# A change to a kernel

A Trainium2 kernel in raw Bass. Each change is traced through the code before it is run; then its result is given, and at the end why.

## The inputs

From the reference program:

~~~python
kernel_name = 'mk_adaln_attn_ffn_d1_seqx_r8_8a01f5'
~~~

The reference program's inputs, by name, type and shape:

~~~text
x: float32 [64, 32, 512]
itok_B_0_15: int32 [64]
itok_B_0_7: int32 [64]
L0_cond_weights: float32 [16, 32, 32]
L0_attn_Wq: float32 [512, 512]
L0_attn_Wk: float32 [128, 512]
L0_attn_Wv: float32 [128, 512]
L0_attn_Wo: float32 [512, 512]
L0_cond2_W: float32 [512, 512]
L0_cond2_Wr: float32 [8, 512]
L0_cond2_A: float32 [8, 16, 512]
L0_cond2_B: float32 [8, 512, 16]
L0_ffn_W: float32 [512, 512]
L0_ffn_bias: float32 [512]
L0_ffn_A: float32 [16, 16, 512]
L0_ffn_Bf: float32 [16, 512, 16]
L0_ffn_coeffs: float32 [16]
L0_ffn_scales: float32 [16]
~~~

## The kernel

This version passes the check below. Parts that the changes do not touch are left out, as marked.

~~~python
from contextlib import ExitStack
import concourse.bass as bass
from concourse import mybir
import numpy as np
P = 128
NSEQ, S, D = 64, 32, 512
SEQ_PER_TILE = P // S
TILES = NSEQ // SEQ_PER_TILE
PAIRS = TILES // 2
SLOTS = 2 * SEQ_PER_TILE
HKV, REP, HD = 8, 4, 16
C = D // P
QKV = D + 2 * HKV * HD
E2, R2 = 8, 16
EF = 16
ROUT = E2 * R2 + E2
FW = ROUT + D
HALF = FW // 2
OUT_A = HALF - ROUT
LANG_BIAS = 5.0
SCALING = 2.0
MASKED = -1.0e30
GATE_STEPS = 13
F32 = mybir.dt.float32
F32R = mybir.dt.float32r
I32 = mybir.dt.int32
U32 = mybir.dt.uint32
ALU = mybir.AluOpType
ACT = mybir.ActivationFunctionType
AX = mybir.AxisListType
K_COS, K_SIN, K_MASK, K_IOTA, K_ID = 0, HD, 2 * HD, 2 * HD + S, 2 * HD + S + E2
K_ALL = K_ID + P
LOOP_FROM, LOOP_TO = 2, PAIRS - 2
def program(nc, x, xT, cond, lang, wcond, wqkv, wo, w2, a2r, b2, wf, af, bf, coeffs, scales, bias, consts, out):
    x_t = x.rearrange("(n b) c f -> n (b c) f", b=SEQ_PER_TILE)
# ... lines 36 to 38 left out
    with ctx:
        def sb(name, shape, dt=F32):
            return ctx.enter_context(nc.sbuf_tensor(name, shape, dt))
        def pb(name, shape):
            return ctx.enter_context(nc.psum_tensor(name, shape, F32))
        def sem(name):
            return ctx.enter_context(nc.semaphore(name))
        def pair_of(name, shape):
            return sb(name + "_hi", shape, F32R), sb(name + "_lo", shape, F32R)
# ... lines 48 to 50 left out
        mask = const[:, K_MASK:K_MASK + S]
        iota = const[:, K_IOTA:K_IOTA + E2]
        ident = const[:, K_ID:K_ID + P]
        cond_sb = sb("cond_sb", [1, NSEQ], I32)
        wqkv_raw = sb("wqkv_raw", [P, C, QKV])
        wqkv_hi, wqkv_lo = pair_of("wqkv", [P, C, QKV])
        wo_raw = sb("wo_raw", [P, C, D])
        wo_hi, wo_lo = pair_of("wo", [P, C, D])
        w2_sb = sb("w2_sb", [P, C, D])
        wf_sb = sb("wf_sb", [P, C, D])
        wfull = sb("wfull", [P, C, D])
        a2r_sb = sb("a2r_sb", [P, C, ROUT])
        b2_sb = sb("b2_sb", [P, C, E2 * R2])
        af_sb = sb("af_sb", [P, 2, D])
        bf_sb = sb("bf_sb", [P, 2, D])
# ... lines 66 to 78 left out
        QT = sb("QT", [P, 2, SEQ_PER_TILE, REP, S])
        Kbd = sb("Kbd", [P, 2, HKV, P])
        Vbd = sb("Vbd", [P, 2, SEQ_PER_TILE, 2, 64])
        v_dram = nc.dram_tensor("v_scratch", [2, P, P], F32).ap()
# ... lines 83 to 86 left out
        PTs = sb("PTs", [P, 2, 2, P])
        oT_hi, oT_lo = pair_of("oT", [P, REP, 2, SEQ_PER_TILE, S])
        xres = sb("xres", [P, C, 2 * P])
        x1 = sb("x1", [P, C, 2 * P])
        x1_hi, x1_lo = pair_of("x1T", [P, C, 2 * P])
        ids = sb("ids", [P, 2], I32)
        lbias = sb("lbias", [P, E2])
        logits = sb("logits", [P, E2])
        top8 = sb("top8", [P, E2])
        idx8 = sb("idx8", [P, E2], U32)
        idxf = sb("idxf", [P, 2])
        gs = sb("gs", [P, 8])
        g_a = sb("g_a", [P, E2])
        gates = sb("gates", [P, E2])
        gh = sb("gh", [P, E2 * R2])
        ghT_hi, ghT_lo = pair_of("ghT", [P, P])
        y = sb("y", [P, 2, D])
        b_mix = pb("b_mix", [P, 512])
        b_qkv = pb("b_qkv", [P, 1024])
        b_out0 = pb("b_out0", [P, 512])
        b_out1 = pb("b_out1", [P, 512])
        b_s = pb("b_s", [P, 512])
        b_pt = pb("b_pt", [P, 512])
        b_o = pb("b_o", [P, 512])
        b_out = [b_out0, b_out1]
        names = """const_in cond_in wqkv_in wo_in prep_in bias_in zeroed wqkv_h wqkv_l wo_h wo_l
            scaled wprod wfull_sb fused_sb fused_h fused_l a2r_h a2r_l
            mixed hT_h hT_l q_done kv_done rope_terms roped v_out qT kT qT_sb kT_sb
            scored masked maxed shifted expd summed inverted normed pT pT_sb pv oT_h oT_l
            wo_done x1_sum x1_h x1_l fin gate_steps gate_exp gated ghT ghT_h ghT_l fin2 y_sb
            xres_in ids_in sp_passed"""
        sm = {n: sem(n) for n in names.split()}
# ... lines 119 to 124 left out
        def steps(engine, body):
            for i in range(-2, LOOP_FROM):
                body(i, i)
            with engine.Fori(LOOP_FROM, LOOP_TO) as i:
                body(i, LOOP_FROM)
            for i in range(LOOP_TO, PAIRS + 2):
                body(i, i)
        def pair(k):
            return 0 <= k < PAIRS
        block = ctx.enter_context(nc.Block())
        @block.sync
        def _(sp):
# ... lines 137 to 140 left out
            def settled():
                sp.wait_ge(sm["cond_in"], 16)
            def load_x(n, t):
                settled()
                sp.dma_start(xt[:, t, :], x_t[2 * n + t]).then_inc(x_in[t], 16)
                for b in range(SEQ_PER_TILE):
                    at = 8 * n + 4 * t + b
                    which = sp.value_load(cond_sb[0:1, bass.ds(at, 1)], min_val=0, max_val=15)
                    sp.dma_start(wbd[S * b:S * b + S, t, S * b:S * b + S],
                                 wcond[bass.ds(which, 1)].rearrange("a c d -> (a c) d")).then_inc(w_in[t], 16)
            def spread_v(t):
                src = v_dram[t].rearrange("(k b) (h g d) -> k (b h) g d", b=SEQ_PER_TILE, h=2, g=4)
                for g in range(4):
                    dst = Vbd[S * g:S * g + S, t, :, :, HD * g:HD * g + HD]
                    sp.dma_start(dst.rearrange("p b h d -> p (b h) d"), src[:, :, g, :]).then_inc(v_in[t], 16)
            def passed():
                sp.sem_inc(sm["sp_passed"], 1)
            def v_to_dram(n, k, t):
                sp.wait_ge(sm["v_out"], 2 * n + t + 1)
                if k > 0:
                    passed()
                    sp.wait_ge(v_in[t], 64 * n)
                sp.dma_start(v_dram[t].rearrange("(k b) c -> b k c", b=SEQ_PER_TILE),
                             vst[:, t, :]).then_inc(v_scr[t], 16)
            def spread_k(n, k, t):
                sp.wait_ge(sm["kT_sb"], 2 * n + t + 1)
                for g in range(HKV):
                    r = slice(HD * g, HD * g + HD)
                    sp.dma_start(Kbd[r, t, g, :], kst[r, t, :]).then_inc(k_in[t], 16)
            def body(i, k):
                if pair(k + 2):
                    if k > -2:
                        sp.wait_ge(sm["mixed"], 2 * (i + 1) + 1)
                    load_x(i + 2, 0)
                if pair(k - 1):
                    if k > 1:
                        sp.wait_ge(sm["gated"], 2 * (i - 2) + 2)
                    settled()
                    sp.dma_start(ids[:, :], lang[i - 1]).then_inc(sm["ids_in"], 16)
                if pair(k):
                    sp.wait_ge(v_scr[1], 16 * (i + 1))
                    if k > 0:
                        passed()
                        sp.wait_ge(sm["pv"], 8 * i)
                    spread_v(1)
                if pair(k - 2):
                    sp.wait_ge(sm["y_sb"], 2 * (2 * (i - 2) + 2))
                    settled()
                    sp.dma_start(out_t[2 * (i - 2) + 1], y[:, 1, :]).then_inc(stored[1], 16)
                if pair(k + 1):
                    v_to_dram(i + 1, k + 1, 0)
                if pair(k + 2):
                    if k > -2:
                        sp.wait_ge(sm["mixed"], 2 * (i + 1) + 2)
                    load_x(i + 2, 1)
                if pair(k + 1):
                    spread_k(i + 1, k + 1, 0)
                if pair(k):
                    if k > 0:
                        sp.wait_ge(sm["x1_sum"], 2 * (i - 1) + 2)
                    settled()
                    sp.dma_start(xres[:, :, :], xT_p[:, :, bass.ds(i * (2 * P), 2 * P)]).then_inc(sm["xres_in"], 16)
                if pair(k + 1):
                    sp.wait_ge(v_scr[0], 16 * (i + 2))
                    if k >= 0:
                        passed()
                        sp.wait_ge(sm["pv"], 8 * i + 4)
                    spread_v(0)
                    v_to_dram(i + 1, k + 1, 1)
                if pair(k - 1):
                    sp.wait_ge(sm["y_sb"], 2 * (2 * (i - 1) + 1))
                    settled()
                    sp.dma_start(out_t[2 * (i - 1)], y[:, 0, :]).then_inc(stored[0], 16)
                if pair(k + 1):
                    spread_k(i + 1, k + 1, 1)
# ... lines 216 to 220 left out
        def _(pool):
            nc.gpsimd.memset(wbd[:, :, :], 0.0).then_inc(sm["zeroed"], 1)
            nc.gpsimd.memset(Kbd[:, :, :, :], 0.0).then_inc(sm["zeroed"], 1)
            nc.gpsimd.memset(Vbd[:, :, :, :, :], 0.0).then_inc(sm["zeroed"], 1)
            def subtract(dst, full, high, signal):
                nc.gpsimd.tensor_tensor(dst, full, high.bitcast(F32), ALU.subtract).then_inc(signal, 1)
            def shift(i, s):
                pool.wait_ge(sm["maxed"], 8 * i + s + 1)
                m = rowmax[:, s % 2, :].unsqueeze(2).broadcast_to([P, HKV, S])
                nc.gpsimd.tensor_tensor(att[:, s % 4], att[:, s % 4], m, ALU.subtract).then_inc(sm["shifted"], 1)
            def normalise(i, s):
                pool.wait_ge(sm["inverted"], 8 * i + s + 1)
                r = rowinv[:, s % 2, :].unsqueeze(2).broadcast_to([P, HKV, S])
                nc.gpsimd.tensor_tensor(att[:, s % 4], att[:, s % 4], r, ALU.mult).then_inc(sm["normed"], 1)
            def rope_sum(n, t):
                pool.wait_ge(sm["rope_terms"], 3 * (2 * n + t) + 3)
                nc.gpsimd.tensor_tensor(qk[:, :, :], rope_cos[:, :, :], rope_sin[:, :, :],
                                        ALU.add).then_inc(sm["roped"], 1)
            def x1_low(p, h):
                pool.wait_ge(sm["x1_h"], 2 * p + h + 1)
                subtract(x1_lo[:, 2 * h:2 * h + 2, :], x1[:, 2 * h:2 * h + 2, :],
                         x1_hi[:, 2 * h:2 * h + 2, :], sm["x1_l"])
            def fused_low(m):
                pool.wait_ge(sm["fused_h"], m + 1)
                if m < C:
                    subtract(fw_lo[:, m, ROUT:FW], fused[:, m % 2, :], fw_hi[:, m, ROUT:FW], sm["fused_l"])
                else:
                    subtract(bc_lo[:, :], fused[:, m % 2, :], bc_hi[:, :], sm["fused_l"])
            def body(i, k):
                for s in range(SLOTS):
                    if pair(k):
                        shift(i, s)
                    if s == 2 and pair(k + 1):
                        rope_sum(i + 1, 0)
                    if s == 7 and pair(k + 1):
                        rope_sum(i + 1, 1)
                    if s == 3 and pair(k - 1):
                        x1_low(i - 1, 0)
                    if pair(k):
                        normalise(i, s)
                    if s == 3 and pair(k - 1):
                        x1_low(i - 1, 1)
                    if k == 0 and s == 0:
                        pool.wait_ge(sm["wo_h"], 1)
                        subtract(wo_lo[:, :, :], wo_raw[:, :, :], wo_hi[:, :, :], sm["wo_l"])
                        pool.wait_ge(sm["a2r_h"], 1)
                        subtract(fw_lo[:, :, 0:ROUT], a2r_sb[:, :, :], fw_hi[:, :, 0:ROUT], sm["a2r_l"])
                    if k == 0 and 4 <= s:
                        fused_low(s - 4)
                if k == 0:
                    fused_low(C)
            steps(pool, body)
        @block.scalar
        def _(act):
# ... lines 275 to 277 left out
            for dst, src in ((af_sb[:, :, :], af), (bf_sb[:, :, :], bf), (wf_sb[:, :, :], wf),
                             (w2_sb[:, :, :], w2), (b2_sb[:, :, :], b2), (a2r_sb[:, :, :], a2r),
                             (cw[:, 0, :], coeffs), (cw[:, 1, :], scales)):
                act.dma_start(dst, src).then_inc(sm["prep_in"], 16)
            act.dma_start(bias_sb[:, :], bias.rearrange("(a n) -> a n", a=1).broadcast_to([P, D])
                          ).then_inc(sm["bias_in"], 16)
            act.wait_ge(sm["wqkv_in"], 32)
            for c in range(C):
                nc.scalar.copy(wqkv_hi[:, c, :], wqkv_raw[:, c, :]).then_inc(sm["wqkv_h"], 1)
            def mix_high(n, t):
                act.wait_ge(sm["mixed"], 2 * n + t + 1)
                nc.scalar.copy(hT_hi[:, t].rearrange("p c n -> p (c n)"), b_mix[:, :]).then_inc(sm["hT_h"], 1)
            def value_copy(n, k, t):
                act.wait_ge(sm["kv_done"], 2 * n + t + 1)
                if k > 0:
                    act.wait_ge(v_scr[t], 16 * n)
                nc.scalar.copy(vst[:, t, :], b_qkv[:, D + P:D + 2 * P]).then_inc(sm["v_out"], 1)
            def qk_copy(n, k, t):
                act.wait_ge(sm["qT"], 2 * n + t + 1)
                src = b_qkv[:, 0:D].rearrange("p (r b s) -> p b r s", r=REP, b=SEQ_PER_TILE)
                nc.scalar.copy(QT[:, t], src).then_inc(sm["qT_sb"], 1)
                act.wait_ge(sm["kT"], 2 * n + t + 1)
                if k > 0:
                    act.wait_ge(k_in[t], 128 * n)
                nc.scalar.copy(kst[:, t, :], b_qkv[:, D:D + P]).then_inc(sm["kT_sb"], 1)
            def probs_T_copy(i, k, s):
                act.wait_ge(sm["pT"], 8 * i + s + 1)
                if k > 0 or s >= 2:
                    act.wait_ge(sm["pv"], 8 * i + s - 1)
                nc.scalar.copy(PTs[:, s % 2].rearrange("p h n -> p (h n)"), b_pt[:, 0:2 * P]).then_inc(sm["pT_sb"], 1)
            def exps(i, s):
                act.wait_ge(sm["shifted"], 8 * i + s + 1)
                nc.scalar.activation(att[:, s % 4], att[:, s % 4], ACT.Exp,
                                     scale=float(HD) ** -0.5).then_inc(sm["expd"], 1)
            def o_high(i, t):
                act.wait_ge(sm["pv"], 8 * i + 4 * t + 4)
                src = b_o[:, :].rearrange("p (b r s) -> p r b s", b=SEQ_PER_TILE, r=REP)
                nc.scalar.copy(oT_hi[:, :, t], src).then_inc(sm["oT_h"], 1)
            def x1_high(p, h):
                act.wait_ge(sm["x1_sum"], 2 * p + h + 1)
                nc.scalar.copy(x1_hi[:, 2 * h:2 * h + 2, :], x1[:, 2 * h:2 * h + 2, :]).then_inc(sm["x1_h"], 1)
            def gate_exp(p, t):
                act.wait_ge(sm["gate_steps"], GATE_STEPS * (2 * p + t) + 4)
                nc.scalar.activation(gs[:, 1:2], gs[:, 0:1], ACT.Exp).then_inc(sm["gate_exp"], 1)
            def gh_high(p, t):
                act.wait_ge(sm["ghT"], 2 * p + t + 1)
                nc.scalar.copy(ghT_hi[:, :], b_mix[:, 0:P]).then_inc(sm["ghT_h"], 1)
            def fused_high(m):
                act.wait_ge(sm["fused_sb"], 2 * m + 2 if m < C else 2 * C + 1)
                dst = fw_hi[:, m, ROUT:FW] if m < C else bc_hi[:, :]
                nc.scalar.copy(dst, fused[:, m % 2, :]).then_inc(sm["fused_h"], 1)
            def body(i, k):
                for s in range(SLOTS):
                    if s == 6 and pair(k):
                        o_high(i, 0)
                    if s < 2:
                        if pair(k - 1):
                            probs_T_copy(i - 1, k - 1, SLOTS - 2 + s)
                    elif pair(k):
                        probs_T_copy(i, k, s - 2)
                    if s == 1 and pair(k - 1):
                        o_high(i - 1, 1)
                    if s == 2 and pair(k + 1):
                        mix_high(i + 1, 1)
                    if s == 3 and pair(k + 1):
                        qk_copy(i + 1, k + 1, 0)
                    if s == 3 and pair(k - 1):
                        x1_high(i - 1, 0)
                    if pair(k):
                        exps(i, s)
                    if s == 0 and pair(k - 2):
                        gate_exp(i - 2, 1)
                        gh_high(i - 2, 1)
                    if s == 1 and pair(k + 1):
                        value_copy(i + 1, k + 1, 0)
                    if s == 3 and pair(k - 1):
                        x1_high(i - 1, 1)
                    if s == 5 and pair(k - 1):
                        gate_exp(i - 1, 0)
                    if s == 6:
                        if pair(k + 1):
                            value_copy(i + 1, k + 1, 1)
                        if pair(k - 1):
                            gh_high(i - 1, 0)
                    if s == 7 and pair(k + 2):
                        mix_high(i + 2, 0)
                    if s == 7 and pair(k + 1):
                        qk_copy(i + 1, k + 1, 1)
                    if s == 0 and k == 0:
                        act.wait_ge(sm["wo_in"], 16)
                        nc.scalar.copy(wo_hi[:, :, :], wo_raw[:, :, :]).then_inc(sm["wo_h"], 1)
                        act.wait_ge(sm["prep_in"], 16 * 8)
                        nc.scalar.copy(fw_hi[:, :, 0:ROUT], a2r_sb[:, :, :]).then_inc(sm["a2r_h"], 1)
                    if k == 0 and 4 <= s:
                        fused_high(s - 4)
                if k == 0:
                    fused_high(C)
            steps(act, body)
        @block.vector
        def _(dve):
            def low(dst, full, high, signal):
                nc.vector.tensor_tensor(dst, full, high.bitcast(F32), ALU.subtract).then_inc(signal, 1)
            def mix_low(n, t):
                dve.wait_ge(sm["hT_h"], 2 * n + t + 1)
                low(hT_lo[:, t].rearrange("p c n -> p (c n)"), b_mix[:, :],
                    hT_hi[:, t].rearrange("p c n -> p (c n)"), sm["hT_l"])
            def rope_products(n, k, t):
                dve.wait_ge(sm["q_done"], 2 * n + t + 1)
                dve.wait_ge(sm["v_out"], 2 * n + t + 1)
                if k > 0 or t > 0:
                    dve.wait_ge(sm["roped"], 2 * n + t)
                heads = (D + P) // HD
                q = b_qkv[:, 0:D + P].rearrange("p (h d) -> p h d", d=HD)
                c_out = rope_cos[:, :, :].rearrange("p c (h d) -> p (c h) d", d=HD)
                s_out = rope_sin[:, :, :].rearrange("p c (h d) -> p (c h) d", d=HD)
                half = HD // 2
                nc.vector.tensor_tensor(c_out, q, cos.unsqueeze(1).broadcast_to([P, heads, HD]),
                                        ALU.mult).then_inc(sm["rope_terms"], 1)
                for lo, hi in ((0, half), (half, 0)):
                    nc.vector.tensor_tensor(s_out[:, :, lo:lo + half], q[:, :, hi:hi + half],
                                            sin[:, lo:lo + half].unsqueeze(1).broadcast_to([P, heads, half]),
                                            ALU.mult).then_inc(sm["rope_terms"], 1)
            def mask_and_max(i, k, s):
                dve.wait_ge(sm["scored"], 8 * i + s + 1)
                m = mask.unsqueeze(1).broadcast_to([P, HKV, S])
                nc.vector.tensor_tensor(att[:, s % 4], b_s[:, 0:HKV * S].rearrange("p (g k) -> p g k", g=HKV), m,
                                        ALU.add).then_inc(sm["masked"], 1)
                dve.wait_ge(sm["masked"], 8 * i + s + 1)
                nc.vector.tensor_reduce(rowmax[:, s % 2, :], att[:, s % 4], AX.X, ALU.max).then_inc(sm["maxed"], 1)
            def row_sums(i, s):
                dve.wait_ge(sm["expd"], 8 * i + s + 1)
                nc.vector.tensor_reduce(rowsum[:, s % 2, :], att[:, s % 4], AX.X, ALU.add).then_inc(sm["summed"], 1)
                dve.wait_ge(sm["summed"], 8 * i + s + 1)
                nc.vector.reciprocal(rowinv[:, s % 2, :], rowsum[:, s % 2, :]).then_inc(sm["inverted"], 1)
            def o_low(i, t):
                dve.wait_ge(sm["oT_h"], 2 * i + t + 1)
                src = b_o[:, :].rearrange("p (b r s) -> p r b s", b=SEQ_PER_TILE, r=REP)
                low(oT_lo[:, :, t], src, oT_hi[:, :, t], sm["oT_l"])
            def add_residual(p, h):
                dve.wait_ge(sm["wo_done"], 2 * p + h + 1)
                dve.wait_ge(sm["xres_in"], 16 * (p + 1))
                nc.vector.tensor_tensor(x1[:, 2 * h:2 * h + 2, :], b_out[h][:, :].rearrange("p (c n) -> p c n", c=2),
                                        xres[:, 2 * h:2 * h + 2, :], ALU.add).then_inc(sm["x1_sum"], 1)
            def gating(p, t):
                done = [GATE_STEPS * (2 * p + t)]
                def step(instruction):
                    done[0] = done[0] + 1
                    instruction.then_inc(sm["gate_steps"], 1)
                    dve.wait_ge(sm["gate_steps"], done[0])
                dve.wait_ge(sm["ids_in"], 16 * (p + 1))
                step(nc.vector.tensor_scalar(lbias[:, :], iota, ids[:, t:t + 1], LANG_BIAS, ALU.is_equal, ALU.mult))
                dve.wait_ge(sm["fin"], 2 * p + t + 1)
                step(nc.vector.tensor_tensor(logits[:, :], b_out0[:, E2 * R2:ROUT], lbias[:, :], ALU.add))
                nc.vector.tensor_copy(gs[:, 6:7], logits[:, 0:1])
                step(nc.vector.max(top8[:, :], logits[:, :]))
                nc.vector.tensor_tensor(gs[:, 0:1], top8[:, 1:2], top8[:, 0:1],
                                        ALU.subtract).then_inc(sm["gate_steps"], 1)
                done[0] = done[0] + 1
                step(nc.vector.max_index(idx8[:, :], top8[:, :], logits[:, :]))
                step(nc.vector.tensor_copy(idxf[:, :], idx8[:, 0:2]))
                dve.wait_ge(sm["gate_exp"], 2 * p + t + 1)
                step(nc.vector.tensor_scalar(gs[:, 2:3], gs[:, 1:2], 1.0, None, ALU.add))
                step(nc.vector.reciprocal(gs[:, 3:4], gs[:, 2:3]))
                nc.vector.tensor_scalar(gs[:, 4:5], gs[:, 3:4], SCALING, None, ALU.mult).then_inc(sm["gate_steps"], 1)
                done[0] = done[0] + 1
                step(nc.vector.tensor_scalar(gs[:, 5:6], gs[:, 3:4], gs[:, 1:2], SCALING, ALU.mult, ALU.mult))
                nc.vector.tensor_scalar(g_a[:, :], iota, idxf[:, 0:1], gs[:, 4:5], ALU.is_equal,
                                        ALU.mult).then_inc(sm["gate_steps"], 1)
                done[0] = done[0] + 1
                step(nc.vector.tensor_scalar(top8[:, :], iota, idxf[:, 1:2], gs[:, 5:6], ALU.is_equal, ALU.mult))
                step(nc.vector.tensor_tensor(gates[:, :], g_a[:, :], top8[:, :], ALU.add))
                nc.vector.tensor_tensor(gh[:, :].rearrange("p (e r) -> p e r", e=E2),
                                        b_out0[:, 0:E2 * R2].rearrange("p (e r) -> p e r", e=E2),
                                        gates[:, :].unsqueeze(2).broadcast_to([P, E2, R2]),
                                        ALU.mult).then_inc(sm["gated"], 1)
            def gh_low(p, t):
                dve.wait_ge(sm["ghT_h"], 2 * p + t + 1)
                low(ghT_lo[:, :], b_mix[:, 0:P], ghT_hi[:, :], sm["ghT_l"])
            def finish(p, k, t):
                dve.wait_ge(sm["fin2"], 2 * p + t + 1)
                if k > 0:
                    dve.wait_ge(stored[t], 16 * p)
                nc.vector.tensor_tensor(y[:, t, 0:OUT_A], b_out0[:, ROUT:HALF], bias_sb[:, 0:OUT_A],
                                        ALU.add).then_inc(sm["y_sb"], 1)
                nc.vector.tensor_tensor(y[:, t, OUT_A:D], b_out1[:, 0:HALF], bias_sb[:, OUT_A:D],
                                        ALU.add).then_inc(sm["y_sb"], 1)
            def full_weight(m):
                dve.wait_ge(sm["wprod"], m + 1)
                nc.vector.tensor_tensor(wfull[:, m, :], b_out[m % 2][:, :], wf_sb[:, m, :],
                                        ALU.add).then_inc(sm["wfull_sb"], 1)
            def fused_weight(m):
                dve.wait_ge(sm["wprod"], C + m + 1)
                if m >= 2:
                    dve.wait_ge(sm["fused_l"], m - 1)
                nc.vector.tensor_copy(fused[:, m % 2, :], b_out[m % 2][:, :]).then_inc(sm["fused_sb"], 1)
                if m < C:
                    dve.wait_ge(sm["fused_sb"], 2 * m + 1)
                    block_m = fused[:, m % 2, P * m:P * m + P]
                    nc.vector.tensor_tensor(block_m, block_m, ident, ALU.add).then_inc(sm["fused_sb"], 1)
            def body(i, k):
                for s in range(SLOTS):
                    if s == 7 and pair(k - 1):
                        finish(i - 1, k - 1, 0)
                    if pair(k):
                        mask_and_max(i, k, s)
                    if s == 0 and pair(k - 2):
                        gating(i - 2, 1)
                    if s == 1 and pair(k - 1):
                        o_low(i - 1, 1)
                    if s == 2 and pair(k + 1):
                        rope_products(i + 1, k + 1, 0)
                    if s == 3 and pair(k + 1):
                        mix_low(i + 1, 1)
                    if s == 3 and pair(k - 1):
                        add_residual(i - 1, 0)
                    if s == 6 and pair(k):
                        o_low(i, 0)
                    if s == 7 and pair(k + 1):
                        rope_products(i + 1, k + 1, 1)
                    if pair(k):
                        row_sums(i, s)
                    if s == 0 and pair(k - 2):
                        gh_low(i - 2, 1)
                    if s == 1 and pair(k - 2):
                        finish(i - 2, k - 2, 1)
                    if s == 3 and pair(k - 1):
                        add_residual(i - 1, 1)
                    if s == 5 and pair(k - 1):
                        gating(i - 1, 0)
                    if s == 6 and pair(k - 1):
                        gh_low(i - 1, 0)
                    if s == 7 and pair(k + 2):
                        mix_low(i + 2, 0)
                    if k == 0 and s == 0:
                        dve.wait_ge(sm["prep_in"], 16 * 8)
                        nc.vector.tensor_tensor(cw[:, 2, :], cw[:, 0, :], cw[:, 1, :], ALU.mult).then_inc(sm["scaled"], 1)
                        dve.wait_ge(sm["scaled"], 1)
                        for e in range(2):
                            nc.vector.tensor_scalar(bf_sb[:, e, :], bf_sb[:, e, :], cw[:, 2, e:e + 1], None,
                                                    ALU.mult).then_inc(sm["scaled"], 1)
                    if k == 0 and s in (1, 2):
                        full_weight(2 * s - 2)
                        full_weight(2 * s - 1)
                    if k == 0 and s == 3:
                        fused_weight(0)
                    if k == 0 and s >= 4:
                        fused_weight(s - 3)
# ... lines 525 to 531 left out
        def _(pe):
            def split_product(dst, chunks, first=True, final=True):
                for c, (sh, sl, mh, ml) in enumerate(chunks):
                    for n, (a, b) in enumerate(((sh, mh), (sh, ml), (sl, mh))):
                        last = nc.tensor.matmul(dst, a, b, start=(first and c == 0 and n == 0),
                                                stop=(final and c == len(chunks) - 1 and n == 2))
                return last
            def mix(n, t):
                pe.wait_ge(x_in[t], 16 * (n + 1))
                pe.wait_ge(w_in[t], 64 * (n + 1))
                for c in range(C):
                    last = nc.tensor.matmul(b_mix[:, P * c:P * c + P], xt[:, t, P * c:P * c + P], wbd[:, t, :],
                                            start=True, stop=True)
                last.then_inc(sm["mixed"], 1)
            def project_q(n, k, t, part):
                if part == 0:
                    pe.wait_ge(sm["hT_l"], 2 * n + t + 1)
                    if k > 0 or t > 0:
                        pe.wait_ge(sm["qT_sb"], 2 * n + t)
                chunks = [(hT_hi[:, t, c], hT_lo[:, t, c], wqkv_hi[:, c, 0:D], wqkv_lo[:, c, 0:D])
                          for c in (2 * part, 2 * part + 1)]
                last = split_product(b_qkv[:, 0:D], chunks, part == 0, part == 1)
                if part == 1:
                    last.then_inc(sm["q_done"], 1)
            def project_kv(n, k, t):
                if k > 0 or t > 0:
                    pe.wait_ge(sm["kT_sb"], 2 * n + t)
                split_product(b_qkv[:, D:QKV], [(hT_hi[:, t, c], hT_lo[:, t, c], wqkv_hi[:, c, D:QKV],
                                                 wqkv_lo[:, c, D:QKV]) for c in range(C)]).then_inc(sm["kv_done"], 1)
            def transpose_qk(n, t):
                pe.wait_ge(sm["roped"], 2 * n + t + 1)
                for r in range(REP):
                    last = nc.tensor.transpose(b_qkv[:, P * r:P * r + P], qk[:, r, :], ident)
                last.then_inc(sm["qT"], 1)
                pe.wait_ge(sm["v_out"], 2 * n + t + 1)
                nc.tensor.transpose(b_qkv[:, D:D + P], qk[:, REP, :], ident).then_inc(sm["kT"], 1)
            def scores(i, k, s):
                t, b = s // SEQ_PER_TILE, s % SEQ_PER_TILE
                if b == 0:
                    pe.wait_ge(k_in[t], 128 * (i + 1))
                    pe.wait_ge(sm["qT_sb"], 2 * i + t + 1)
                if k > 0 or s > 0:
                    pe.wait_ge(sm["masked"], 8 * i + s)
                nc.tensor.matmul(b_s[:, 0:HKV * S], QT[:, t, b].rearrange("p r s -> p (r s)"),
                                 Kbd[:, t, :, S * b:S * b + S], start=True, stop=True).then_inc(sm["scored"], 1)
            def probs_T(i, k, s):
                pe.wait_ge(sm["normed"], 8 * i + s + 1)
                if k > 0 or s > 0:
                    pe.wait_ge(sm["pT_sb"], 8 * i + s)
                for h in range(2):
                    last = nc.tensor.transpose(b_pt[:, P * h:P * h + P],
                                               att[:, s % 4, 4 * h:4 * h + 4].rearrange("p g k -> p (g k)"), ident)
                last.then_inc(sm["pT"], 1)
            def values(i, k, s):
                t, b = s // SEQ_PER_TILE, s % SEQ_PER_TILE
                pe.wait_ge(sm["pT_sb"], 8 * i + s + 1)
                if b == 0:
                    pe.wait_ge(v_in[t], 64 * (i + 1))
                    if k > 0 or t > 0:
                        pe.wait_ge(sm["oT_l"], 2 * i + t)
                for h in range(2):
                    last = nc.tensor.matmul(b_o[64 * h:64 * h + 64, P * b:P * b + P], Vbd[:, t, b, h, :],
                                            PTs[:, s % 2, h, :], start=True, stop=True)
                last.then_inc(sm["pv"], 1)
            def output_projection(p, k, h):
                if h == 0:
                    if k > 0:
                        pe.wait_ge(sm["y_sb"], 4 * p)
                    else:
                        pe.wait_ge(sm["fused_sb"], 2 * C + 1)
                        pe.wait_ge(sm["wo_l"], 1)
                    pe.wait_ge(sm["oT_l"], 2 * p + 2)
                for c in (2 * h, 2 * h + 1):
                    o = [(wo_hi[:, r, P * c:P * c + P], wo_lo[:, r, P * c:P * c + P],
                          oT_hi[:, r].rearrange("p t b s -> p (t b s)"), oT_lo[:, r].rearrange("p t b s -> p (t b s)"))
                         for r in range(REP)]
                    last = split_product(b_out[h][:, 256 * (c % 2):256 * (c % 2) + 256], o)
                last.then_inc(sm["wo_done"], 1)
            def output_layers(p, k, t, part):
                if part == 0 and t == 0:
                    pe.wait_ge(sm["x1_l"], 2 * p + 2)
                    if k == 0:
                        pe.wait_ge(sm["fused_l"], C + 1)
                        pe.wait_ge(sm["a2r_l"], 1)
                if part == 0 and t == 1:
                    pe.wait_ge(sm["y_sb"], 2 * (2 * p + 1))
                for c in (2 * part, 2 * part + 1):
                    tok = slice(P * t, P * t + P)
                    for n, (a, b) in enumerate(((x1_hi, fw_hi), (x1_hi, fw_lo), (x1_lo, fw_hi))):
                        for h in range(2):
                            last = nc.tensor.matmul(b_out[h][:, 0:HALF], a[:, c, tok], b[:, c, HALF * h:HALF * h + HALF],
                                                    start=(c == 0 and n == 0), stop=(c == C - 1 and n == 2))
                if part == 1:
                    last.then_inc(sm["fin"], 1)
            def transpose_gated(p, t):
                pe.wait_ge(sm["gated"], 2 * p + t + 1)
                nc.tensor.transpose(b_mix[:, 0:P], gh[:, :], ident).then_inc(sm["ghT"], 1)
            def add_experts(p, t):
                pe.wait_ge(sm["ghT_l"], 2 * p + t + 1)
                for n, (a, b) in enumerate(((ghT_hi, bc_hi), (ghT_hi, bc_lo), (ghT_lo, bc_hi))):
                    nc.tensor.matmul(b_out0[:, ROUT:HALF], a[:, :], b[:, 0:OUT_A], start=False, stop=(n == 2),
                                     skip_group_check=True)
                    last = nc.tensor.matmul(b_out1[:, 0:HALF], a[:, :], b[:, OUT_A:D], start=False, stop=(n == 2),
                                            skip_group_check=True)
                last.then_inc(sm["fin2"], 1)
            def update_product(m):
                if m == 0:
                    pe.wait_ge(sm["prep_in"], 16 * 8)
                    pe.wait_ge(sm["scaled"], 3)
                if m >= 2:
                    pe.wait_ge(sm["wfull_sb"], m - 1)
                for e in range(2):
                    last = nc.tensor.matmul(b_out[m % 2][:, :], af_sb[:, e, P * m:P * m + P], bf_sb[:, e, :],
                                            start=(e == 0), stop=(e == 1))
                last.then_inc(sm["wprod"], 1)
            def fused_product(m):
                pe.wait_ge(sm["wfull_sb"], C)
                if m >= 2:
                    pe.wait_ge(sm["fused_sb"], 2 * (m - 2) + 1)
                for c in range(C):
                    left = w2_sb[:, c, P * m:P * m + P] if m < C else b2_sb[:, c, :]
                    last = nc.tensor.matmul(b_out[m % 2][:, :], left, wfull[:, c, :], start=(c == 0), stop=(c == C - 1))
                last.then_inc(sm["wprod"], 1)
            def body(i, k):
                a_next, a_after, w_now, w_tail = pair(k + 1), pair(k + 2), pair(k - 1), pair(k - 2)
                for s in range(SLOTS):
                    if pair(k):
                        scores(i, k, s)
                    late = pair(k - 1) if s < 2 else pair(k)
                    before = (i - 1, k - 1, SLOTS - 2 + s) if s < 2 else (i, k, s - 2)
                    if late:
                        probs_T(*before)
                    if s == 0:
                        if a_next:
                            project_q(i + 1, k + 1, 0, 0)
                            project_q(i + 1, k + 1, 0, 1)
                        if w_tail:
                            transpose_gated(i - 2, 1)
                    if s == 1:
                        if late:
                            values(*before)
                        if a_next:
                            project_kv(i + 1, k + 1, 0)
                        if w_tail:
                            add_experts(i - 2, 1)
                        if a_next:
                            if w_tail:
                                pe.wait_ge(sm["ghT_l"], 2 * (i - 2) + 2)
                            mix(i + 1, 1)
                        if k == 0:
                            update_product(0)
                            update_product(1)
                    if s == 2:
                        if w_now:
                            output_projection(i - 1, k - 1, 0)
                        if k == 0:
                            update_product(2)
                            update_product(3)
                    if s == 3:
                        if a_next:
                            transpose_qk(i + 1, 0)
                        if w_now:
                            output_projection(i - 1, k - 1, 1)
                        if k == 0:
                            fused_product(0)
                    if s == 4:
                        if a_next:
                            project_q(i + 1, k + 1, 1, 0)
                        if w_now:
                            output_layers(i - 1, k - 1, 0, 0)
                        if k == 0:
                            fused_product(1)
                    if s == 5:
                        if w_now:
                            output_layers(i - 1, k - 1, 0, 1)
                        if a_next:
                            project_q(i + 1, k + 1, 1, 1)
                        if k == 0:
                            fused_product(2)
                    if s == 6:
                        if a_next:
                            project_kv(i + 1, k + 1, 1)
                        if w_now:
                            transpose_gated(i - 1, 0)
                        if k == 0:
                            fused_product(3)
                    if s == 7:
                        if a_after:
                            if w_now:
                                pe.wait_ge(sm["ghT_l"], 2 * (i - 1) + 1)
                            mix(i + 2, 0)
                        if w_now:
                            output_layers(i - 1, k - 1, 1, 0)
                            output_layers(i - 1, k - 1, 1, 1)
                        if k == 0:
                            fused_product(4)
                    if late and s != 1:
                        values(*before)
                    if s == 6 and w_now:
                        add_experts(i - 1, 0)
                    if s == 7 and a_next:
                        transpose_qk(i + 1, 1)
            pe.wait_ge(sm["const_in"], 16)
            pe.wait_ge(sm["wqkv_l"], C)
            steps(pe, body)
_OUT = (NSEQ, S, D)
def kernel(x, itok_B_0_15, itok_B_0_7, L0_cond_weights, L0_attn_Wq, L0_attn_Wk, L0_attn_Wv, L0_attn_Wo,
           L0_cond2_W, L0_cond2_Wr, L0_cond2_A, L0_cond2_B, L0_ffn_W, L0_ffn_bias, L0_ffn_A, L0_ffn_Bf,
           L0_ffn_coeffs, L0_ffn_scales):
    import concourse.bacc as _bacc
    from concourse.bass_utils import run_bass_kernel_spmd as _run
    def chunked(w, n=C):
        return np.ascontiguousarray(np.asarray(w).reshape(n, P, -1).transpose(1, 0, 2))
    x = np.ascontiguousarray(x)
    q_rows = np.asarray(L0_attn_Wq).reshape(HKV, REP, HD, D).transpose(1, 0, 2, 3).reshape(D, D)
    qkv_rows = np.concatenate([q_rows, np.asarray(L0_attn_Wk), np.asarray(L0_attn_Wv)], 0)
    o_cols = np.asarray(L0_attn_Wo).reshape(D, HKV, REP, HD).transpose(2, 1, 3, 0).reshape(D, D)
    a2 = np.asarray(L0_cond2_A).reshape(E2 * R2, D)
    a2r = np.concatenate([a2, np.asarray(L0_cond2_Wr)], 0).T
    b2 = np.asarray(L0_cond2_B).transpose(1, 0, 2).reshape(D, E2 * R2)
    bf = np.asarray(L0_ffn_Bf).transpose(0, 2, 1).reshape(EF * 16, D)
    lang = np.asarray(itok_B_0_7).reshape(PAIRS, 2, SEQ_PER_TILE, 1)
    lang = np.broadcast_to(lang, (PAIRS, 2, SEQ_PER_TILE, S)).reshape(PAIRS, 2, P).transpose(0, 2, 1)
    inv = (1.0 / 10000.0 ** (np.arange(0, HD, 2, dtype=np.float32) / np.float32(HD))).astype(np.float32)
    ang = np.outer(np.arange(S, dtype=np.float32), inv)
    c, s_ = np.cos(ang), np.sin(ang)
    consts = np.zeros((P, K_ALL), np.float32)
    consts[:, K_COS:K_COS + HD] = np.tile(np.concatenate([c, c], 1), (SEQ_PER_TILE, 1))
    consts[:, K_SIN:K_SIN + HD] = np.tile(np.concatenate([-s_, s_], 1), (SEQ_PER_TILE, 1))
    consts[:, K_MASK:K_MASK + S] = np.tile(np.triu(np.full((S, S), MASKED, np.float32), 1), (REP, 1))
    consts[:, K_IOTA:K_IOTA + E2] = np.arange(E2)
    consts[:, K_ID:K_ID + P] = np.eye(P)
    given = {
# ... lines 765 to 784 left out
    for name, a in given.items():
        arrays[f"{name}_dram"] = a
        args[name] = nc.dram_tensor(f"{name}_dram", a.shape, mybir.dt.from_np(a.dtype), kind="ExternalInput").ap()
    out = nc.dram_tensor("out_dram", _OUT, F32, kind="ExternalOutput").ap()
# ... lines 789 to 792 left out
~~~

## The check

Each version is built for the chip and then run in the instruction-level simulator with its race detector on. The run must end, and the outputs must be finite and agree with the reference within bounds. A version can fail by a data race, a semaphore race, a deadlock, NaN or inf, wrong values, a read of memory that it has not written, or a refusal by the build. The simulator fills memory that was never written with NaN and refuses most reads of bytes that still belong to an earlier tile.

## Change 1, to the kernel above

~~~diff
--- before.py
+++ after.py
@@ -20,7 +20,7 @@
 LANG_BIAS = 5.0
 SCALING = 2.0
 MASKED = -1.0e30
-GATE_STEPS = 13
+GATE_STEPS = 11
 F32 = mybir.dt.float32
 F32R = mybir.dt.float32r
 I32 = mybir.dt.int32
@@ -96,7 +96,8 @@
         idx8 = sb("idx8", [P, E2], U32)
         idxf = sb("idxf", [P, 2])
         gs = sb("gs", [P, 8])
-        g_a = sb("g_a", [P, E2])
+        first = sb("first", [P, E2])
+        second = sb("second", [P, E2])
         gates = sb("gates", [P, E2])
         gh = sb("gh", [P, E2 * R2])
         ghT_hi, ghT_lo = pair_of("ghT", [P, P])
@@ -335,8 +336,8 @@
                             probs_T_copy(i - 1, k - 1, SLOTS - 2 + s)
                     elif pair(k):
                         probs_T_copy(i, k, s - 2)
-                    if s == 1 and pair(k - 1):
-                        o_high(i - 1, 1)
+                    if s == 1 and pair(k - 2):
+                        gh_high(i - 2, 1)
                     if s == 2 and pair(k + 1):
                         mix_high(i + 1, 1)
                     if s == 3 and pair(k + 1):
@@ -347,7 +348,8 @@
                         exps(i, s)
                     if s == 0 and pair(k - 2):
                         gate_exp(i - 2, 1)
-                        gh_high(i - 2, 1)
+                    if s == 1 and pair(k - 1):
+                        o_high(i - 1, 1)
                     if s == 1 and pair(k + 1):
                         value_copy(i + 1, k + 1, 0)
                     if s == 3 and pair(k - 1):
@@ -420,9 +422,11 @@
                                         xres[:, 2 * h:2 * h + 2, :], ALU.add).then_inc(sm["x1_sum"], 1)
             def gating(p, t):
                 done = [GATE_STEPS * (2 * p + t)]
-                def step(instruction):
+                def count(instruction):
                     done[0] = done[0] + 1
                     instruction.then_inc(sm["gate_steps"], 1)
+                def step(instruction):
+                    count(instruction)
                     dve.wait_ge(sm["gate_steps"], done[0])
                 dve.wait_ge(sm["ids_in"], 16 * (p + 1))
                 step(nc.vector.tensor_scalar(lbias[:, :], iota, ids[:, t:t + 1], LANG_BIAS, ALU.is_equal, ALU.mult))
@@ -430,26 +434,19 @@
                 step(nc.vector.tensor_tensor(logits[:, :], b_out0[:, E2 * R2:ROUT], lbias[:, :], ALU.add))
                 nc.vector.tensor_copy(gs[:, 6:7], logits[:, 0:1])
                 step(nc.vector.max(top8[:, :], logits[:, :]))
-                nc.vector.tensor_tensor(gs[:, 0:1], top8[:, 1:2], top8[:, 0:1],
-                                        ALU.subtract).then_inc(sm["gate_steps"], 1)
-                done[0] = done[0] + 1
+                count(nc.vector.tensor_tensor(gs[:, 0:1], top8[:, 1:2], top8[:, 0:1], ALU.subtract))
                 step(nc.vector.max_index(idx8[:, :], top8[:, :], logits[:, :]))
                 step(nc.vector.tensor_copy(idxf[:, :], idx8[:, 0:2]))
+                count(nc.vector.tensor_scalar(first[:, :], iota, idxf[:, 0:1], None, ALU.is_equal))
                 dve.wait_ge(sm["gate_exp"], 2 * p + t + 1)
-                step(nc.vector.tensor_scalar(gs[:, 2:3], gs[:, 1:2], 1.0, None, ALU.add))
-                step(nc.vector.reciprocal(gs[:, 3:4], gs[:, 2:3]))
-                nc.vector.tensor_scalar(gs[:, 4:5], gs[:, 3:4], SCALING, None, ALU.mult).then_inc(sm["gate_steps"], 1)
-                done[0] = done[0] + 1
-                step(nc.vector.tensor_scalar(gs[:, 5:6], gs[:, 3:4], gs[:, 1:2], SCALING, ALU.mult, ALU.mult))
-                nc.vector.tensor_scalar(g_a[:, :], iota, idxf[:, 0:1], gs[:, 4:5], ALU.is_equal,
-                                        ALU.mult).then_inc(sm["gate_steps"], 1)
-                done[0] = done[0] + 1
-                step(nc.vector.tensor_scalar(top8[:, :], iota, idxf[:, 1:2], gs[:, 5:6], ALU.is_equal, ALU.mult))
-                step(nc.vector.tensor_tensor(gates[:, :], g_a[:, :], top8[:, :], ALU.add))
-                nc.vector.tensor_tensor(gh[:, :].rearrange("p (e r) -> p e r", e=E2),
-                                        b_out0[:, 0:E2 * R2].rearrange("p (e r) -> p e r", e=E2),
-                                        gates[:, :].unsqueeze(2).broadcast_to([P, E2, R2]),
-                                        ALU.mult).then_inc(sm["gated"], 1)
+                count(nc.vector.tensor_scalar(gs[:, 2:3], gs[:, 1:2], 1.0 / SCALING, 1.0 / SCALING, ALU.mult, ALU.add))
+                step(nc.vector.tensor_scalar(second[:, :], iota, idxf[:, 1:2], gs[:, 1:2], ALU.is_equal, ALU.mult))
+                count(nc.vector.reciprocal(gs[:, 3:4], gs[:, 2:3]))
+                step(nc.vector.tensor_tensor(gates[:, :], first[:, :], second[:, :], ALU.add))
+                nc.vector.scalar_tensor_tensor(out=gh[:, :].rearrange("p (e r) -> p e r", e=E2),
+                                               in0=b_out0[:, 0:E2 * R2].rearrange("p (e r) -> p e r", e=E2),
+                                               scalar=gs[:, 3:4], in1=gates[:, :].unsqueeze(2).broadcast_to([P, E2, R2]),
+                                               op0=ALU.mult, op1=ALU.mult).then_inc(sm["gated"], 1)
             def gh_low(p, t):
                 dve.wait_ge(sm["ghT_h"], 2 * p + t + 1)
                 low(ghT_lo[:, :], b_mix[:, 0:P], ghT_hi[:, :], sm["ghT_l"])
@@ -476,12 +473,14 @@
                     nc.vector.tensor_tensor(block_m, block_m, ident, ALU.add).then_inc(sm["fused_sb"], 1)
             def body(i, k):
                 for s in range(SLOTS):
+                    if pair(k):
+                        mask_and_max(i, k, s)
                     if s == 7 and pair(k - 1):
                         finish(i - 1, k - 1, 0)
-                    if pair(k):
-                        mask_and_max(i, k, s)
                     if s == 0 and pair(k - 2):
                         gating(i - 2, 1)
+                    if s == 1 and pair(k - 2):
+                        gh_low(i - 2, 1)
                     if s == 1 and pair(k - 1):
                         o_low(i - 1, 1)
                     if s == 2 and pair(k + 1):
@@ -496,8 +495,6 @@
                         rope_products(i + 1, k + 1, 1)
                     if pair(k):
                         row_sums(i, s)
-                    if s == 0 and pair(k - 2):
-                        gh_low(i - 2, 1)
                     if s == 1 and pair(k - 2):
                         finish(i - 2, k - 2, 1)
                     if s == 3 and pair(k - 1):
@@ -593,24 +590,25 @@
                     last = nc.tensor.matmul(b_o[64 * h:64 * h + 64, P * b:P * b + P], Vbd[:, t, b, h, :],
                                             PTs[:, s % 2, h, :], start=True, stop=True)
                 last.then_inc(sm["pv"], 1)
-            def output_projection(p, k, h):
-                if h == 0:
+            def output_projection(p, k, c):
+                if c == 0:
                     if k > 0:
                         pe.wait_ge(sm["y_sb"], 4 * p)
                     else:
                         pe.wait_ge(sm["fused_sb"], 2 * C + 1)
                         pe.wait_ge(sm["wo_l"], 1)
                     pe.wait_ge(sm["oT_l"], 2 * p + 2)
-                for c in (2 * h, 2 * h + 1):
-                    o = [(wo_hi[:, r, P * c:P * c + P], wo_lo[:, r, P * c:P * c + P],
-                          oT_hi[:, r].rearrange("p t b s -> p (t b s)"), oT_lo[:, r].rearrange("p t b s -> p (t b s)"))
-                         for r in range(REP)]
-                    last = split_product(b_out[h][:, 256 * (c % 2):256 * (c % 2) + 256], o)
-                last.then_inc(sm["wo_done"], 1)
+                o = [(wo_hi[:, r, P * c:P * c + P], wo_lo[:, r, P * c:P * c + P],
+                      oT_hi[:, r].rearrange("p t b s -> p (t b s)"), oT_lo[:, r].rearrange("p t b s -> p (t b s)"))
+                     for r in range(REP)]
+                last = split_product(b_out[c // 2][:, 256 * (c % 2):256 * (c % 2) + 256], o)
+                if c % 2:
+                    last.then_inc(sm["wo_done"], 1)
             def output_layers(p, k, t, part):
-                if part == 0 and t == 0:
-                    pe.wait_ge(sm["x1_l"], 2 * p + 2)
-                    if k == 0:
+                if t == 0:
+                    pe.wait_ge(sm["x1_sum"], 2 * p + 2)
+                    pe.wait_ge(sm["x1_l"], 2 * p + part + 1)
+                    if part == 0 and k == 0:
                         pe.wait_ge(sm["fused_l"], C + 1)
                         pe.wait_ge(sm["a2r_l"], 1)
                 if part == 0 and t == 1:
@@ -665,13 +663,13 @@
                         if a_next:
                             project_q(i + 1, k + 1, 0, 0)
                             project_q(i + 1, k + 1, 0, 1)
+                    if s == 1:
                         if w_tail:
                             transpose_gated(i - 2, 1)
-                    if s == 1:
+                        if a_next:
+                            project_kv(i + 1, k + 1, 0)
                         if late:
                             values(*before)
-                        if a_next:
-                            project_kv(i + 1, k + 1, 0)
                         if w_tail:
                             add_experts(i - 2, 1)
                         if a_next:
@@ -684,14 +682,17 @@
                     if s == 2:
                         if w_now:
                             output_projection(i - 1, k - 1, 0)
+                            output_projection(i - 1, k - 1, 1)
                         if k == 0:
                             update_product(2)
                             update_product(3)
                     if s == 3:
+                        if w_now:
+                            output_projection(i - 1, k - 1, 2)
                         if a_next:
                             transpose_qk(i + 1, 0)
                         if w_now:
-                            output_projection(i - 1, k - 1, 1)
+                            output_projection(i - 1, k - 1, 3)
                         if k == 0:
                             fused_product(0)
                     if s == 4:
@@ -711,24 +712,28 @@
                     if s == 6:
                         if a_next:
                             project_kv(i + 1, k + 1, 1)
+                        if late:
+                            values(*before)
                         if w_now:
                             transpose_gated(i - 1, 0)
                         if k == 0:
                             fused_product(3)
                     if s == 7:
+                        if w_now:
+                            add_experts(i - 1, 0)
                         if a_after:
                             if w_now:
                                 pe.wait_ge(sm["ghT_l"], 2 * (i - 1) + 1)
                             mix(i + 2, 0)
+                        if late:
+                            values(*before)
                         if w_now:
                             output_layers(i - 1, k - 1, 1, 0)
                             output_layers(i - 1, k - 1, 1, 1)
                         if k == 0:
                             fused_product(4)
-                    if late and s != 1:
+                    if late and s not in (1, 6, 7):
                         values(*before)
-                    if s == 6 and w_now:
-                        add_experts(i - 1, 0)
                     if s == 7 and a_next:
                         transpose_qk(i + 1, 1)
             pe.wait_ge(sm["const_in"], 16)
~~~

### Trace

1. Hunks in order.
 - `GATE_STEPS` goes from 13 to 11, which scales the `gate_steps` waits on DVE and ACT.
 - `g_a` is replaced by `first` and `second`, each `[P, 8]` F32.
 - ACT: `gh_high(i-2,1)` moves from s=0 to s=1; `o_high(i-1,1)` moves behind `exps(i,1)`.
 - `gating`: a `count` helper, a new gate formula, and a `scalar_tensor_tensor` that writes `gh`.
 - DVE body: `finish(i-1,0)` goes behind `mask_and_max` at s=7; `gh_low(i-2,1)` moves from s=0 to s=1.
 - PE: `output_projection` is per chunk c; `output_layers` waits on `x1_sum` and on `x1_l` by part.
 - PE body: `transpose_gated(i-2,1)` goes to s=1; `project_kv(i+1,0)` goes before `values`; c=2 goes before `transpose_qk`; `values` at s=6 and s=7 is moved; `add_experts(i-1,0)` goes to s=7 ahead of `mix`.

2. Does the count match 11? The signalled instructions are lbias 1, logits 2, max 3, gs0 4, max_index 5, idxf 6, first 7, gs2 8, second 9, reciprocal 10, gates 11. For p=0,t=0 the end value is 11, for t=1 it is 22, and each call starts at `GATE_STEPS * (2 * p + t)`. ACT waits for base+4, which is still the gs0 subtraction. The constant agrees.

3. Is each read behind a wait? The Trainium skill's Vector engine page says a same-engine read after write is not made safe by the drain, so each pair needs one.
 - `first` reads `idxf` (6): `step` waited for 6.
 - gs2 and `second` read `gs[:, 1:2]`, written by ACT: the `gate_exp` wait precedes both.
 - The reciprocal reads gs2 (8): `step(second)` waited for 9, and the eight earlier increments are all in that total.
 - gates reads `first` (7) and `second` (9): also under 9.
 - The final instruction reads gs3 (10) and `gates` (11): `step(gates)` waited for 11.
 Both counted-only results are therefore covered by the following `step`.

4. Values: gs2 = e/2 + 1/2, so gs3 = 2/(1+e). The first expert gets 1 times gs3, the second e times gs3. The old code gave SCALING/(1+e) and SCALING·e/(1+e). They are the same apart from rounding.

5. Operands of the new instruction: `in0` is PSUM `b_out0`, `in1` is SBUF `gates` broadcast as `[P, 8, 16]`, the scalar is `[P, 1]` SBUF, and `out` is SBUF fp32. There is one PSUM tensor input, and every start is partition 0, so the different-quadrant rule is not met. `first` and `second` are written whole before being read. Net growth is 32 bytes per partition.

6. Overwrites of `gh` and `gs`: can `gating(i-1,0)` rewrite `gh` while `transpose_gated(i-2,1)` reads it? DVE passes `gh_low(i-2,1)` at s=1, which needs `ghT_h`, which ACT signals after `ghT`. That precedes s=5. The next call at s=0 is behind `gh_low(i-1,0)` at s=6. Covered both ways. ACT writes gs1 only after the next call's base+4, after the old readers were waited for.

7. s=0 and s=1, middle trip i=10.
 - PE s=0: scores(10,0), probs_T(9,6), both project_q parts, values(9,6).
 - DVE: mask 0, then gating(8,1), which needs `fin` from the previous body's s=7 and `gate_exp` from ACT after exps(10,0). None of these needs row_sums(10,0).
 - PE s=1: scores(10,1) needs masked 81, already given. probs_T(9,7) follows, then transpose_gated(8,1), which needs `gated` 18 from DVE s=0. project_kv needs kT_sb 22 from the previous body.
 - ACT s=1: probs_T_copy(9,7), then gh_high waits for `ghT`, which PE issues before it waits for anything of ACT's s=1. Then exps(10,1), o_high(9,1) with pv 80 from values(9,7), and value_copy.
 - DVE s=1: mask 1, gh_low, o_low, row_sums. exps(10,1) needs only shift, and Pool needs maxed(10,1), already issued.
 No cycle.

8. `b_mix` at the moved transpose: does mix(11,0) still have readers? project_q(11,0) waits `hT_l` ≥ 23 in s=0, ahead of the transpose, and DVE's low read follows ACT's high read. mix(11,1) comes behind add_experts and its `ghT_l` wait. In bodies without a_next no mix is pending. Closed.

9. `output_projection`: c=0,1 write `b_out0` and c=1 signals; c=2,3 write `b_out1` and c=3 signals. `wo_done` still rises 2 per pair. For p=9 the c=0 wait `y_sb` ≥ 36 covers both earlier reads through finish(8,1). add_residual(9,0) reads bank `b_out0` while PE writes `b_out1`, so there is no bank conflict. c=1's `start` clears the bank's bits, but c=0's group is complete and its data remain, as the Trainium skill's PSUM page states. transpose_qk between c=2 and c=3 needs rope work from s=2 of DVE and Pool, independent of c=3.

10. `output_layers`: part 0 reads chunks 0,1 of x1_hi/x1_lo. `x1_l` ≥ 2p+1 follows x1_low(p,0), which itself waited for `x1_h`. Part 0 also writes both banks; could DVE still be reading `b_out1` for h=1? The added `x1_sum` ≥ 2p+2 closes that. Part 1 reads chunks 2,3 under 2p+2. The t=1 pass comes later on PE. Overwriting x1 for p+1 follows `wo_done`, behind these waits.

11. s=6: PE does scores(10,6), probs_T(10,4), project_kv(11,1), values(10,4), transpose_gated(9,0). values needs `oT_l` 21: ACT's o_high(10,0) starts s=6 with pv 84 from PE s=5, and DVE's o_low(10,0) precedes its row_sums. `pT_sb` 85 precedes ACT's gh_high. DVE's gh_low is last. No cycle.

12. s=7: add_experts(9,0) needs `ghT_l` 19 from DVE s=6, whose inputs do not need PE s=7. DVE does mask 7 first (scored is given at the start of PE s=7), then finish(9,0). mix(12,0) is behind `ghT_l`. values(10,5) needs ACT's first s=7 copy only. output_layers(9,1) needs `y_sb` 38 from finish(9,0), so both output banks have been read. ACT's mix_high and qk_copy follow that order.

13. Ends: at k=0 there is no w_now or w_tail, and the weight products keep their places. At k=16 (w_now, w_tail and the last two late values at s=0,1) and k=17 (w_tail only) the gate_exp, gated, ghT, ghT_l, fin2 order holds with gh_high at s=1. values runs once per slot: s=1, 6, 7 explicitly, the others by `late and s not in (1, 6, 7)`.

14. Weighing: no fault was met. The riskiest new access is part 0 of `output_layers` overwriting `b_out1` with only half of `x1_l` required; `pe.wait_ge(sm["x1_sum"], 2 * p + 2)` closes it. The forecast is a pass. The left-out lines do not decide any step.

Verdict before the run: it passes the check (chance of passing: 90 in 100).

### Result

The version passed the check.

## Why change 1 passed

A near version failed with a data race:

~~~text
PsumBankConflict: PSUM bank conflict (core 0): PE WRITE(b_out1) and the earlier DVE READ(b_out1) both use PSUM bank 4, partitions 0-31, and nothing orders them: the earlier instruction is DVE instruction #93 and engine PE is only synchronized with DVE instructions through #90.
Prior Instruction I-1965 : DVE TensorTensor wait:S[xres_in]>=16 out=[dt.float32@x1_set+512:[[1024, 128], [1, 512]]] in=[dt.float32@b_out1_set:[[512, 128], [1, 512]], dt.float32@xres_set+512:[[1024, 128], [1, 512]]] op=AluOpType.add  update:S[x1_sum]++1
[cut]
~~~

From that version to this one:

~~~diff
--- before.py
+++ after.py
@@ -607,4 +607,5 @@
             def output_layers(p, k, t, part):
                 if t == 0:
+                    pe.wait_ge(sm["x1_sum"], 2 * p + 2)
                     pe.wait_ge(sm["x1_l"], 2 * p + part + 1)
                     if part == 0 and k == 0:
~~~

The easiest place to break is `output_layers` with t=0, part=0. It now starts when only chunks 0 and 1 of x1 are split: `pe.wait_ge(sm["x1_l"], 2 * p + part + 1)` asks for 2p+1. Yet its inner loop `for h in range(2)` writes both `b_out0` and `b_out1`, and `b_out1` is still the source of `add_residual(p, 1)`.

In the earlier kernel `x1_l` ≥ 2p+2 covered that read. Pool's `x1_low(p, 1)` waits for ACT's `x1_high(p, 1)`, which waits for `x1_sum` ≥ 2p+2, and that follows the read. A count of 2p+1 reaches back only to `add_residual(p, 0)`.

`pe.wait_ge(sm["x1_sum"], 2 * p + 2)` restores the order. The near version lacks only this line. Its message names DVE I-1965, waiting for `xres_in` ≥ 16 (so p=0), writing the second half of x1 from `b_out1`, against a PE write of that bank. The PE instruction is cut; it is likely the first h=1 matmul of part 0.

The deciding rule comes from the message: two engines' accesses to one PSUM bank and partitions need an order. The Trainium skill's PSUM page agrees, per bank and quadrant. The simulator pass settles nothing about the chip; not run there.

The trace in hindsight. The forecast was right. Step 10 decided it: it asked whether DVE could still be reading `b_out1` and closed that with the added `x1_sum` wait, the very line the near version lacks. Step 14 named the same access as the riskiest.

One false count, in step 3: "Both counted-only results". `gating` calls `count` directly four times, for `gs[:, 0:1]`, `first`, `gs[:, 2:3]` and the reciprocal. The first is read by ACT behind `gate_steps` base+4; the other three are covered on DVE by totals 9 and 11, as the step's own lines show. The conclusion stands.

Steps 7 to 9 and 11 to 13 also use indices that do not occur. `PAIRS` is 8 (`TILES` is 64 // 4 = 16, halved), so `steps` runs bodies -2 to 9 and its loop takes i from 2 to 5. There is no trip i=10 and no pair 8 to 12, and the last two bodies that step 13 calls k=16 and k=17 are k=8 and k=9. The orders argued there come from formulas in i, so they hold for a loop trip that exists, and the end cases hold at k=8 and k=9.

The result settles, for the simulator, the reordering in steps 7, 11 and 12, which ran without deadlock. No step rested on left-out lines.

To carry over. When a wait is weakened so that a matmul stage can start on half its input, check each PSUM bank the stage writes as well as the operands it reads: the old, larger count may also have ordered another engine's last read of a bank.
